# A change to a kernel

A Trainium2 kernel in raw Bass for eight cores. Each change is traced through the code before it is run; then its result is given, and at the end why.

## The inputs

From the reference program:

~~~python
kernel_name = 'mk_seq_postln_d1_jaxref_2048_37e4fd'
def setup_inputs(seed: int = 0):
    np.random.seed(seed)
    _w = jnp.asarray
    def _L0_attn_setup():
        import jax, jax.numpy as jnp
        import numpy as np
        D_MODEL = 2048
        HEADS = 16
        HEAD_DIM = D_MODEL // HEADS
        key = jax.random.key(seed)
        k1, k2, k3 = jax.random.split(key, 3)
        B, S = (1, 2048)
        x = jax.random.normal(k1, (B, S, D_MODEL), dtype=jnp.float32)
        Wqkv_w = jax.random.normal(k2, (D_MODEL + 2 * HEAD_DIM, D_MODEL), dtype=jnp.float32) * D_MODEL ** (-0.5)
        Wqkv_b = jnp.zeros((D_MODEL + 2 * HEAD_DIM,), dtype=jnp.float32)
        out_w = jax.random.normal(k3, (D_MODEL, D_MODEL), dtype=jnp.float32) * D_MODEL ** (-0.5)
        out_b = jnp.zeros((D_MODEL,), dtype=jnp.float32)
        return {'x': x, 'Wqkv_w': Wqkv_w, 'Wqkv_b': Wqkv_b, 'out_w': out_w, 'out_b': out_b}
    _L0_attn_in = _L0_attn_setup()
    def _L0_ffn_setup():
        import jax, jax.numpy as jnp
        import numpy as np
        N_HEAD = 16
        N_EMBD = 2048
        R = 8
        HEAD_DIM = N_EMBD // N_HEAD
        D_STD = HEAD_DIM - R
        THRESHOLD = 0.1
        B, T = (4, 1024)
        key = jax.random.key(seed)
        k1, k2, k3, k4, k5 = jax.random.split(key, 5)
        fused_dim = 2 * N_HEAD * D_STD + N_EMBD + 2 * N_HEAD * R
        x = jax.random.normal(k1, (B, T, N_EMBD), dtype=jnp.float32)
        Wa = jax.random.normal(k2, (N_EMBD, fused_dim), dtype=jnp.float32) * 0.02
        Wp = jax.random.normal(k3, (N_EMBD, N_EMBD), dtype=jnp.float32) * 0.02
        w_std = jax.random.uniform(k4, (N_HEAD,), dtype=jnp.float32, minval=0.3, maxval=0.7)
        w_rec = jax.random.uniform(k5, (N_HEAD,), dtype=jnp.float32)
        return {'x': x, 'Wa': Wa, 'Wp': Wp, 'w_std': w_std, 'w_rec': w_rec}
    _L0_ffn_in = _L0_ffn_setup()
    _d = {
        "L0_attn_x": _L0_attn_in["x"],
        "L0_attn_Wqkv_w": _L0_attn_in["Wqkv_w"],
        "L0_attn_Wqkv_b": _L0_attn_in["Wqkv_b"],
        "L0_attn_out_w": _L0_attn_in["out_w"],
        "L0_attn_out_b": _L0_attn_in["out_b"],
        "L0_ffn_Wa": _L0_ffn_in["Wa"],
        "L0_ffn_Wp": _L0_ffn_in["Wp"],
        "L0_ffn_w_std": _L0_ffn_in["w_std"],
        "L0_ffn_w_rec": _L0_ffn_in["w_rec"],
    }
    _x0 = _d["L0_attn_x"]
    _d["L0_attn_x"] = jax.random.normal(jax.random.fold_in(jax.random.key(seed), 1), (8, 2048, 2048), dtype=_x0.dtype)
    del _x0
    return _d
~~~

## The kernel

This version passes the check below. Parts that the changes do not touch are left out, as marked.

~~~python
import math
import contextlib
from collections import deque
import numpy as np
import concourse.bass as bass
import concourse.mybir as mybir
from concourse.bass_utils import run_bass_kernel_spmd
F32 = mybir.dt.float32
BF16 = mybir.dt.bfloat16
AF = mybir.ActivationFunctionType
ALU = mybir.AluOpType
AX = mybir.AxisListType
S = 2048
D = 2048
H = 16
NCH = D // 128
NJ = S // 128
NW = S // 512
# ... lines 19 to 24 left out
WS0 = B0 + 65536
WV0 = WS0 + 3 * 4096
X0 = WV0 + 8192
class Prog:
    def __init__(self, nc):
# ... lines 30 to 35 stand in the diff
    def do(self, eng, fn, waits=(), inc=None, inc_by=1):
        flat = []
        for t in waits:
            if t is None:
                continue
            if isinstance(t, list):
                flat.extend(x for x in t if x is not None)
# ... lines 43 to 45 left out
        if inc is not None:
            self.sem(inc)
            self.counts[inc] += inc_by
            tokv = (inc, self.counts[inc])
        self.items[eng].append((fn, flat, inc, inc_by))
        return tokv
    def pe(self, fn, waits=(), inc=True):
        return self.do("tensor", fn, waits=waits, inc="mm" if inc else None)
    def ve(self, fn, waits=()):
        return self.do("vector", fn, waits=waits, inc="ve")
    def ac(self, fn, waits=()):
        return self.do("scalar", fn, waits=waits, inc="ac")
    def gp(self, fn, waits=()):
        return self.do("gpsimd", fn, waits=waits, inc="gp")
    def dma(self, eng, sem, out_ap, in_ap, waits=(), **kw):
        def fn(e, out_ap=out_ap, in_ap=in_ap, kw=kw):
            return e.dma_start(out_ap, in_ap, **kw)
        return self.do(eng, fn, waits=waits, inc=sem, inc_by=16)
    def emit(self):
        nc = self.nc
        with contextlib.ExitStack() as es:
            handles = {n: es.enter_context(nc.semaphore(n)) for n in self.counts}
            with nc.Block() as block:
                for eng_name in ENGINES:
# ... lines 70 to 72 left out
                    def body(eng, items=items):
                        waited = {}
                        for fn, waits, inc, inc_by in items:
                            for (sname, val) in waits:
                                if waited.get(sname, 0) < val:
# ... lines 78 to 91 left out
STEPS = head_steps()
NST = len(STEPS)
WIN_END = [max(i for i, s in enumerate(STEPS) if s[0] == w) for w in range(NW)]
WIN_BEG = [min(i for i, s in enumerate(STEPS) if s[0] == w) for w in range(NW)]
def pieces(w, kind, chunk):
    if kind == "full":
        return [(chunk, 0, 0, 512), (chunk + 1, 0, 512, 512)]
    if kind == "a":
        return [(chunk, 0, 0, 512), (chunk + 1, 128, 512, 384)]
    return [(chunk, 256, 0, 256), (chunk + 1, 384, 256, 128)]
def build_program():
    nc = bass.Bass("TRN2", target_bir_lowering=False)
    x_d = nc.dram_tensor("x", [S, D], F32, kind="ExternalInput")
    xT_d = nc.dram_tensor("xT", [NW, 128, NCH, 512], F32, kind="ExternalInput")
# ... lines 106 to 122 stand in the diff
    cpos = [CONST0]
    def const(name, shape, dt):
        size = 4 if dt == F32 else 2
        for n in shape[1:]:
            size *= n
        off = cpos[0]
        cpos[0] += (size + 31) // 32 * 32
        assert cpos[0] <= A0
        return at(name, shape, dt, off)
    bqk = const("bqk_sb", [128, 18], F32)
    bqs = const("bqs", [128, H], F32)
    bv = const("bv_sb", [128, 128], F32)
    strip = const("strip", [128, 224], BF16)
    csel = const("csel_sb", [128, H], F32)
    wrecb = const("wrec_sb", [128, H], F32)
    colk = const("colk", [128, H], F32)
    colq = const("colq", [128, H], F32)
# ... lines 140 to 146 stand in the diff
    lnm = [const(f"lnm{i}", [128, 1], F32) for i in range(2)]
    lms = [const(f"lms{i}", [128, 1], F32) for i in range(2)]
    lvar = [const(f"lvar{i}", [128, 1], F32) for i in range(2)]
    lrec = [const(f"lrec{i}", [128, 1], F32) for i in range(2)]
    linv = [const(f"linv{i}", [128, 1], F32) for i in range(2)]
    bufA = at("bufA", [128, H * S], BF16, A0)
    bufB = at("bufB", [128, H * S], BF16, B0)
    ws = [at(f"ws{i}", [128, NCH * 128], BF16, WS0 + 4096 * i) for i in range(3)]
    wk1 = at("wk1", [128, NCH * 128], BF16, WV0)
    wv1 = at("wv1", [128, NCH * 128], BF16, WV0 + 4096)
    wv2 = at("wv2", [128, NCH * 256], BF16, WV0)
    def row(name, off, cols, dt):
        return at(name, [128, cols], dt, X0 + off)
    kT = row("kT", 0, S, BF16)
    v1 = row("v1", 4096, S, BF16)
    q1 = [row(f"q1_{i}", 8192 + 4096 * i, S, BF16) for i in range(2)]
    pt1 = [row(f"pt1_{i}", 16384 + 2048 * i, 1024, BF16) for i in range(4)]
    acc1 = row("acc1", 32768, 1024, F32)
    hi1 = row("hi1", 36864, 512, BF16)
    lo1 = row("lo1", 37888, 512, BF16)
    cf1 = [row(f"cf1_{i}", 38912 + 2048 * i, 512, F32) for i in range(5)]
    cf1.append(row("cf1_5", 55296, 512, F32))
    rb1 = [row(f"rb1_{i}", 49152 + 2048 * i, 512, F32) for i in range(2)]
    r41 = row("r41", 53248, 512, F32)
# ... lines 171 to 177 stand in the diff
    pt2 = [row(f"pt2_{i}", 28672 + 2048 * i, 1024, BF16) for i in range(4)]
    acc2 = row("acc2", 36864, 1024, F32)
    hi2 = row("hi2", 40960, 512, BF16)
    lo2 = row("lo2", 41984, 512, BF16)
    cf2 = [row(f"cf2_{i}", 43008 + 2048 * i, 512, F32) for i in range(5)]
    rb2 = [row("rb2", 53248, 512, F32)]
    r42 = row("r42", 55296, 512, F32)
# ... lines 185 to 188 left out
    pj = [ps("pj0", 512), ps("pj1", 512)]
    c_ps = ps("c_ps", 512)
    l_ps = ps("l_ps", 512)
    banks = [pj[0][:, :], pj[1][:, :], s_ps[0][:, 0:512], s_ps[0][:, 512:1024],
             s_ps[1][:, 0:512], s_ps[1][:, 512:1024], c_ps[:, :], l_ps[:, :]]
    bank_free = [None] * 8
    pj_free = [None, None]
    pj_turn = [0]
    def next_pj():
        b = pj_turn[0] % 2
        pj_turn[0] += 1
        return b
# ... lines 201 to 206 left out
    def load_x(w, parts):
        n = NCH // parts
        for i in range(parts):
            t = P.dma("gpsimd", f"xt{w}_{i}", xT3[:, i * n:(i + 1) * n, w * 512:(w + 1) * 512],
# ... lines 211 to 213 left out
    tok_wk = P.dma("gpsimd", "lwk", wk1[:, :], wq_d[16, :, :])
    load_x(0, 4)
    tok_wv = P.dma("gpsimd", "lwv", wv1[:, :], wq_d[17, :, :])
    ws_tok = [None] * 3
    ws_tok[0] = P.dma("gpsimd", "ws0", ws[0][:, :], wq_d[0, :, :])
    load_x(1, 2)
    load_x(2, 2)
# ... lines 221 to 226 stand in the diff
    t0 = P.ve(lambda v: v.tensor_scalar_max(csel[:, :], csel[:, :], 1e-8), waits=[tok_cs])
    tok_m01 = P.ve(lambda v: v.tensor_single_scalar(m01[:, :], wrecb[:, :], 0.1, ALU.is_gt),
                   waits=[tok_wr])
    tok_ck = P.ac(lambda s: s.activation(colk[:, :], csel[:, :], AF.Sqrt), waits=[t0])
    tok_cq = P.ac(lambda s: s.mul(colq[:, :], colk[:, :], ISQ), waits=[tok_ck])
    def gen_proj(lhs, rhs, waits_of, evac, free_after=None):
        b = next_pj()
        tok = None
        for c in range(NCH):
            wt = waits_of(c)
            if c == 0:
                wt = wt + [pj_free[b]]
            tok = P.pe(lambda t, c=c, b=b: t.matmul(pj[b][:, :], lhs(c), rhs(c),
                                                    start=(c == 0), stop=(c == NCH - 1)),
                       waits=wt, inc=(c == NCH - 1))
            if c == NCH - 1:
                pj_free[b] = evac(pj[b], tok)
                if free_after is not None:
                    free_after(tok)
            yield 1.0
    def run(gen):
        for _ in gen:
# ... lines 249 to 264 stand in the diff
            self.pt_pe = [None] * 4
            self.pt_ve = [None] * 4
            self.c_free = None
            self.cf_ok = {}
            self.cf_free = [None] * len(cf)
            self.hl_src_read = None
            self.hl_free = None
            self.hi_ok = None
            self.lo_ok = None
            self.fold_ok = None
            self.l_tok = {}
            self.r_tok, self.ro_tok = {}, {}
            self.rb_ok = {}
            self.rb_free = [None] * len(rb)
            self.norm_tok = {}
# ... lines 280 to 285 left out
        def feed(self, target):
            while self.used < target:
                cost = next(self.stream, None) if self.stream is not None else None
                if cost is None:
                    self.stream = None
                    cost = target - self.used
                self.used += cost
                while self.inserts and self.inserts[0][0] <= self.used:
                    self.inserts.popleft()[1]()
        def insert(self, after, fn):
# ... lines 296 to 324 stand in the diff
            if i == 0:
                self.shift(h)
            sp = s_ps[g % 2]
            q, k = self.qbuf(h), self.kbuf(h)
            pcs = pieces(w, kind, chunk)
            def mm(t):
                last = None
                for (c, q0, o, n) in pcs:
                    last = t.matmul(sp[:, o:o + n], k[:, c * 128:(c + 1) * 128],
                                    q[:, w * 512 + q0:w * 512 + q0 + n], start=True, stop=True)
                return last
            self.s_tok[g] = P.pe(mm, waits=[self.q_ok[(h, w)], self.k_ok[(h, chunk // 4)],
                                            self.exp_tok.get(g - 2)] +
                                 ([bank_free[2 + 2 * (g % 2)], bank_free[3 + 2 * (g % 2)]]
# ... lines 339 to 344 left out
            self.exp_tok[g] = P.ac(lambda s: s.activation(pt[:, 0:n], sp[:, 0:n], AF.Exp,
                                                          bias=mbias[h % 2][:, :]),
                                   waits=[self.s_tok[g], self.mb_ok[h], self.pt_pe[b],
                                          self.pt_ve[b]] + (self.first_pt if g < 4 else []))
            ok = self.exp_tok[g]
            if kind != "full":
                step = pcs[1][2]
                blk = pt[:, 0:2 * step].rearrange("p (b n) -> p b n", b=2)[:, :, 0:128]
                ok = P.gp(lambda g_: g_.affine_select(
                    out=blk, in_=blk, pattern=[[0, 2], [1, 128]], compare_op=ALU.is_ge,
                    fill=0.0, base=0, channel_multiplier=-1), waits=[ok])
            self.p_ok[g] = ok
            self.sums(g)
        def sums(self, g):
            h, i = g // NST, g % NST
            w, kind, chunk = STEPS[i]
# ... lines 361 to 364 left out
            if w == 0:
# ... lines 366 to 370 left out
                else:
                    t1 = P.ve(lambda v: v.tensor_add(acc[:, 768:1024], acc[:, 768:1024],
                                                     pt[:, 0:256]), waits=[ok, self.acc_ok])
# ... lines 374 to 386 left out
            elif kind == "full":
                t = P.ve(lambda v: v.tensor_add(acc[:, :], acc[:, :], pt[:, :]),
                         waits=[ok, self.acc_ok])
            elif kind == "a":
                P.ve(lambda v: v.tensor_add(acc[:, 0:512], acc[:, 0:512], pt[:, 0:512]),
                     waits=[ok, self.acc_ok])
                t = P.ve(lambda v: v.tensor_add(acc[:, 640:1024], acc[:, 640:1024],
                                                pt[:, 512:896]))
            else:
                P.ve(lambda v: v.tensor_add(acc[:, 256:512], acc[:, 256:512], pt[:, 0:256]),
                     waits=[ok, self.acc_ok])
                t = P.ve(lambda v: v.tensor_add(acc[:, 896:1024], acc[:, 896:1024],
                                                pt[:, 256:384]))
            self.acc_ok = t
            self.pt_ve[g % 4] = t
            if i == WIN_END[w]:
                if w > 0:
                    t = P.ve(lambda v: v.tensor_add(acc[:, 0:512], acc[:, 0:512],
                                                    acc[:, 512:1024]), waits=[t])
                self.fold_ok = t
        def split_hi(self, w):
            src = self.acc[:, 512:1024] if w == 0 else self.acc[:, 0:512]
            self.hi_ok = P.ac(lambda s: s.copy(self.hi[:, :], src),
                              waits=[self.fold_ok, self.hl_free])
        def split_lo(self, w):
            src = self.acc[:, 512:1024] if w == 0 else self.acc[:, 0:512]
            self.lo_ok = P.ve(lambda v: v.tensor_sub(self.lo[:, :], src, self.hi[:, :]),
                              waits=[self.hi_ok, self.fold_ok, self.hl_free])
# ... lines 415 to 447 stand in the diff
            pt = self.pt[g % 4]
            pcs = pieces(w, kind, chunk)
            beg, end = i == WIN_BEG[w], i == WIN_END[w]
            def mm(t):
                last = None
                for n_, (c, q0, o, n) in enumerate(pcs):
                    last = t.matmul(c_ps[:, q0:q0 + n], self.vbuf(h)[:, c * 128:(c + 1) * 128],
                                    pt[:, o:o + n], start=(beg and n_ == 0),
                                    stop=(end and n_ == 1))
                return last
            t = P.pe(mm, waits=[self.p_ok[g], self.v_ok[(h, chunk)], self.v_ok[(h, chunk + 1)]] +
                     ([self.c_free, bank_free[6]] if beg else []))
# ... lines 460 to 468 stand in the diff
            h, i = g // NST, g % NST
# ... lines 470 to 481 stand in the diff
            for g in range(n):
                h, i = g // NST, g % NST
                if g + 1 < n:
                    self.scores(g + 1)
                if i in WIN_END:
                    self.split_hi(WIN_END.index(i))
                self.side(g)
                self.feed(target(h, i))
                self.values(g)
                if i in self.L_AT:
# ... lines 492 to 507 stand in the diff
        ws_tok[n % 3] = P.dma("gpsimd", f"ws{n % 3}", ws[n % 3][:, :], src, waits=[tok_free])
    def q1_group(h, w):
        wt = ws[h % 3]
        lw = ws_tok[h % 3]
        def evac(b, tok):
            at1.q_ok[(h, w)] = P.ac(lambda s: s.activation(
                q1[h % 2][:, w * 512:(w + 1) * 512], b[:, :], AF.Identity,
                bias=bqs[:, h:h + 1], scale=ISQ),
                waits=[tok, tok_bqs, at1.s_done.get((h - 2, w))])
            return at1.q_ok[(h, w)]
        def after(tok):
            if w == NW - 1 and h + 3 < H:
                load_ws(h + 3, wq_d[h + 3, :, :], tok)
            if w == NW - 1 and h == H - 1:
                at1.proj_end = tok
        return gen_proj(lambda c: wt[:, c * 128:(c + 1) * 128], lambda c: xt(c, w),
                        lambda c: [lw, tok_x[(w, c)]], evac, after)
    def k1_group(w):
        def evac(b, tok):
            t = P.ac(lambda s: s.activation(kT[:, w * 512:(w + 1) * 512], b[:, :], AF.Identity,
                                            bias=bqk[:, 16:17]), waits=[tok] + tok_small)
# ... lines 529 to 533 left out
    def v1_group(w):
        b = next_pj()
        t = None
        for j in range(4):
            def mm(te, j=j):
                last = None
                for c in range(NCH):
                    s0 = c * S + w * 512 + j * 128
                    last = te.matmul(pj[b][:, j * 128:(j + 1) * 128], bufB[:, s0:s0 + 128],
                                     wv1[:, c * 128:(c + 1) * 128],
                                     start=(c == 0), stop=(c == NCH - 1))
                return last
            t = P.pe(mm, waits=[tok_wv, tok_x[(w, NCH - 1)], pj_free[b]])
        o = 4 * w * 128
        t = P.ve(lambda v: v.tensor_add(
            v1[:, o:o + 512].rearrange("p (j f) -> p j f", j=4),
            pj[b][:, :].rearrange("p (j f) -> p j f", j=4),
            bv[:, :].unsqueeze(1).broadcast_to([128, 4, 128])), waits=[t] + tok_small)
        for j in range(4):
# ... lines 553 to 564 stand in the diff
        for h in range(1, H):
            for w in range(2 if h == 1 else 0, NW):
# ... lines 567 to 581 stand in the diff
        state = {"zrel": [None] * 4, "sq": None}
        def next_bank():
            b = turn[0] % 8
            turn[0] += 1
            return b
        def heads(b, j, ew, hs, waits, inc):
            def mm(t):
                last = None
                for h in hs:
                    last = t.matmul(banks[b], ctx[:, h * S + j * 128:h * S + (j + 1) * 128],
                                    wbuf[:, (ew * H + h) * 512:(ew * H + h + 1) * 512],
                                    start=(h == 0), stop=(h == H - 1))
                return last
            return P.pe(mm, waits=waits, inc=inc)
        def load_z(j, waits):
            ztok[j % 4] = P.dma("sync", f"zl{j % 4}", zs[j % 4][:, :],
                                resid[j * 128:(j + 1) * 128, :], waits=waits)
        def add_bias(j):
            if bias_tok is not None:
                z = zs[j % 4]
                ztok[j % 4] = P.gp(lambda g: g.tensor_add(z[:, :], z[:, :], bo[:, :]),
                                   waits=[ztok[j % 4], bias_tok])
        def evict(b, j, ew, tok):
# ... lines 605 to 607 left out
            t = P.ve(lambda v: v.scalar_tensor_tensor(zc, banks[b], 1.0, zc, op0=ALU.mult,
                                                      op1=ALU.add, accum_out=cs[:, ew:ew + 1]),
                     waits=[tok, ztok[j % 4]])
# ... lines 611 to 619 left out
        def layernorm(j):
            e = j % 2
            z = zs[j % 4]
            cs, cq = cols(j)
            a = P.ve(lambda v: v.reduce_sum(lsum[e][:, :], cs[:, :], axis=AX.X),
                     waits=[state[("stt", j)]])
            a = P.ve(lambda v: v.tensor_scalar_mul(lnm[e][:, :], lsum[e][:, :], -1.0 / D),
                     waits=[a])
            a = P.ve(lambda v: v.tensor_scalar(lms[e][:, :], lnm[e][:, :], lnm[e][:, :], EPS,
                                               op0=ALU.mult, op1=ALU.subtract), waits=[a])
            q = P.ve(lambda v: v.reduce_sum(lsq[e][:, :], cq[:, :], axis=AX.X),
                     waits=[state[("sq", j)]])
            a = P.ve(lambda v: v.scalar_tensor_tensor(lvar[e][:, :], lsq[e][:, :], 1.0 / D,
                                                      lms[e][:, :], op0=ALU.mult,
                                                      op1=ALU.subtract), waits=[a, q])
            a = P.ve(lambda v: v.reciprocal(lrec[e][:, :], lvar[e][:, :]), waits=[a])
            a = P.ac(lambda s: s.activation(linv[e][:, :], lrec[e][:, :], AF.Sqrt), waits=[a])
# ... lines 637 to 644 stand in the diff
                for j in range(4):
                    heads(bs[j], j, 0, range(H - 1),
# ... lines 647 to 656 stand in the diff
                for j in range(4):
                    evict(bs[j], j, 0, ts[j])
            else:
                for j in range(4):
                    t = heads(bs[j], j, ew, range(H), [w_tok[ew], bank_free[bs[j]]], True)
                    evict(bs[j], j, ew, t)
                    if ew == 3:
                        state[("pe", j)] = t
        for j in range(4):
            state["pe"] = state[("pe", j)]
            layernorm(j)
            if j + 4 < NJ:
                load_z(j + 4, state["zrel"][j])
                add_bias(j + 4)
        for j in range(4, NJ):
            for ew in range(4):
                b = next_bank()
                t = heads(b, j, ew, range(H), [bank_free[b]], True)
                evict(b, j, ew, t)
                state["pe"] = t
            layernorm(j)
            if j + 4 < NJ:
                load_z(j + 4, state["zrel"][j % 4])
                add_bias(j + 4)
# ... lines 681 to 701 stand in the diff
        jb = j % 2
        tok_store = P.dma("sync", f"st{j % 4}", x2_d[j * 128:(j + 1) * 128, :], z[:, :],
                          waits=[tok])
        tok_bf = P.ac(lambda s: s.copy(x2bf[jb][:, :], z[:, :]),
                      waits=[tok, st1["tp"][jb]])
        st1["tp"][jb] = P.dma(
            "sync", f"tp{jb}",
            bufA[:, :].rearrange("p (c s) -> p c s", c=NCH)[:, :, j * 128:(j + 1) * 128],
            x2bf[jb][:, :].rearrange("p (c f) -> p c f", c=NCH),
# ... lines 711 to 722 stand in the diff
    def slot(h, which):
        return (2 * h + which) % 3
    blend_ok = {}
    def blend(h):
# ... lines 727 to 729 left out
        a = P.ve(lambda v: v.tensor_sub(lt, kt, qt),
                 waits=[ws_tok[slot(h, 0)], ws_tok[slot(h, 1)], tok_m01, blend_ok.get(h - 1)])
        a = P.ve(lambda v: v.tensor_scalar_mul(lt, lt, m01[:, h:h + 1]), waits=[a])
        P.ve(lambda v: v.tensor_add(qt, qt, lt), waits=[a])
        blend_ok[h] = P.ve(lambda v: v.tensor_sub(kt, kt, lt), waits=[a])
    def x2_waits(w):
        return [x2t_ok[4 * w + j] for j in range(4)]
    zguard = {("q", 0): zrel1[0], ("k", 0): zrel1[0], ("k", 1): zrel1[2], ("q", 1): zrel1[3]}
    vguard = [zrel1[1], zrel1[1] + zrel1[2], zrel1[2]]
    def qk2_group(h, w, kind):
# ... lines 740 to 743 left out
        def evac(b, tok):
            prev = at2.s_done.get((h - 2, w if kind == "q" else NW - 1))
            t = P.ac(lambda s: s.activation(buf[:, w * 512:(w + 1) * 512], b[:, :], AF.Copy,
                                            scale=col[:, h:h + 1]),
                     waits=[tok, tok_cq, prev] + zguard[(kind, h % 2)])
# ... lines 749 to 762 left out
    def v2_pair(g, t0):
        b = next_pj()
        tok = None
        for n in range(2 * NCH):
            tt, c = n // NCH, n % NCH
            s0 = c * S + (t0 + tt) * 128
            wt = [tok_wv2[0], x2t_ok[t0 + tt]] + ([pj_free[b]] if n == 0 else [])
            tok = P.pe(lambda t, tt=tt, c=c, s0=s0: t.matmul(
                pj[b][:, tt * 256:(tt + 1) * 256], bufA[:, s0:s0 + 128],
                wv2[:, c * 256:(c + 1) * 256], start=(c == 0), stop=(c == NCH - 1)),
                waits=wt, inc=(n == 2 * NCH - 1))
            if n == 2 * NCH - 1:
                for i in range(2):
                    h = 2 * g + i
                    src = pj[b][:, :].rearrange("p (t f) -> p t f", t=2)[:, :, i * 128:(i + 1) * 128]
                    dst = v2[h % 3][:, t0 * 128:(t0 + 2) * 128].rearrange("p (t f) -> p t f", t=2)
                    te = P.ve(lambda v, src=src, dst=dst: v.tensor_copy(dst, src),
                              waits=[tok, at2.pv_done.get(h - 3)] + vguard[h % 3])
                    at2.v_ok[(h, t0)] = te
                    at2.v_ok[(h, t0 + 1)] = te
                pj_free[b] = te
                if t0 == NJ - 2 and g + 1 < H // 2:
                    tok_wv2[0] = P.dma("gpsimd", "lwk", wv2[:, :], wv_d[g + 1, :, :], waits=[tok])
            yield 0.5
    blend(0)
    for w in range(3):
        run(qk2_group(0, w, "q"))
    for w in range(3):
        run(qk2_group(0, w, "k"))
    for t in range(0, 12, 2):
        run(v2_pair(0, t))
    run(qk2_group(0, 3, "q"))
# ... lines 795 to 802 stand in the diff
            for kind in ("q", "k"):
# ... lines 804 to 811 stand in the diff
                        yield u
    at2.stream = stream2()
    def begin2(h):
        return 384.0 * (h // 2) + (128.0 if h % 2 else 0.0)
    def lead2(h):
        return 36.0 if h % 2 else 0.0
    def target2(h, i):
        a = begin2(h) + lead2(h)
# ... lines 820 to 827 stand in the diff
        bank_free[4 + i] = at2.exp_tok[n1 - 1]
    bank_free[6] = at2.c_free
    ztok[0] = ztok[1] = ztok[2] = ztok[3] = None
    stored = [None] * 4
    def finish2(j, z, tok):
# ... lines 833 to 839 stand in the diff
    P.emit()
    root.close()
    return nc
_NC_CACHE = None
def kernel(L0_attn_x, L0_attn_Wqkv_w, L0_attn_Wqkv_b, L0_attn_out_w, L0_attn_out_b,
           L0_ffn_Wa, L0_ffn_Wp, L0_ffn_w_std, L0_ffn_w_rec):
    global _NC_CACHE
    if _NC_CACHE is None:
        _NC_CACHE = build_program()
    nc = _NC_CACHE
    f = np.float32
    x = np.ascontiguousarray(np.asarray(L0_attn_x, dtype=f))
    wqkv = np.asarray(L0_attn_Wqkv_w, dtype=f)
    bqkv = np.asarray(L0_attn_Wqkv_b, dtype=f)
    wout = np.asarray(L0_attn_out_w, dtype=f)
    wa = np.asarray(L0_ffn_Wa, dtype=f)
    wp = np.asarray(L0_ffn_Wp, dtype=f)
    wstd = np.asarray(L0_ffn_w_std, dtype=f)
    wrec = np.asarray(L0_ffn_w_rec, dtype=f)
    def chunked(a):
        n = a.shape[1]
        return np.ascontiguousarray(
            a.reshape(NCH, 128, n).transpose(1, 0, 2)).reshape(128, NCH * n)
    wqT = wqkv.T
    woT = wout.T
    nstd = H * 120
    heads = []
    for h in range(H):
        q = np.concatenate([wa[:, h * 120:(h + 1) * 120],
                            wa[:, 5888 + h * 8:5888 + (h + 1) * 8]], axis=1)
        k = np.concatenate([wa[:, nstd + h * 120:nstd + (h + 1) * 120],
                            wa[:, 6016 + h * 8:6016 + (h + 1) * 8]], axis=1)
        heads.append(np.stack([chunked(q), chunked(k)]))
    base = {
# ... lines 874 to 886 stand in the diff
    }
    in_maps = []
    for b in range(8):
        m = dict(base)
        m["x"] = np.ascontiguousarray(x[b])
        m["xT"] = np.ascontiguousarray(
            x[b].T.reshape(NCH, 128, NW, 512).transpose(2, 1, 0, 3))
        in_maps.append(m)
    res = run_bass_kernel_spmd(nc, in_maps, core_ids=list(range(8)))
    out = np.stack([res.results[b]["out"] for b in range(8)], axis=0).astype(np.float32)
    return out
~~~

## The check

Each version is built for the chip and then run in the instruction-level simulator with its race detector on. The run must end, and the outputs must be finite and agree with the reference within bounds. A version can fail by a data race, a semaphore race, a deadlock, NaN or inf, wrong values, a read of memory that it has not written, or a refusal by the build. The simulator fills memory that was never written with NaN and refuses most reads of bytes that still belong to an earlier tile.

## Change 1, to the kernel above

~~~diff
--- before.py
+++ after.py
@@ -30,6 +30,8 @@
         self.nc = nc
         self.items = {e: [] for e in ENGINES}
         self.counts = {}
+    def tok(self, name):
+        return (name, self.counts[name])
     def sem(self, name):
         self.counts.setdefault(name, 0)
         return name
@@ -106,17 +108,16 @@
     wq_d = nc.dram_tensor("wq", [18, 128, NCH * 128], F32, kind="ExternalInput")
     bqk_d = nc.dram_tensor("bqk", [128, 18], F32, kind="ExternalInput")
     bv_d = nc.dram_tensor("bv", [128, 128], F32, kind="ExternalInput")
-    wo_d = nc.dram_tensor("wo", [4, 128, H * 512], F32, kind="ExternalInput")
+    wo_d = nc.dram_tensor("wo", [4, H, 128, 512], F32, kind="ExternalInput")
     bo_d = nc.dram_tensor("bo", [128, D], F32, kind="ExternalInput")
     wqk_d = nc.dram_tensor("wqk", [H, 2, 128, NCH * 128], F32, kind="ExternalInput")
     wv_d = nc.dram_tensor("wv", [H // 2, 128, NCH * 256], F32, kind="ExternalInput")
-    wp_d = nc.dram_tensor("wp", [4, 128, H * 512], F32, kind="ExternalInput")
+    wp_d = nc.dram_tensor("wp", [4, H, 128, 512], F32, kind="ExternalInput")
     csel_d = nc.dram_tensor("csel", [128, H], F32, kind="ExternalInput")
     wrec_d = nc.dram_tensor("wrecb", [128, H], F32, kind="ExternalInput")
     out_d = nc.dram_tensor("out", [S, D], F32, kind="ExternalOutput")
     x2_d = nc.dram_tensor("x2_res", [S, D], F32, kind="Internal")
     rr_d = nc.dram_tensor("rr_res", [2 * H, NW, 512], F32, kind="Internal")
-    mx_d = nc.dram_tensor("mx_res", [2 * H, 128], F32, kind="Internal")
     P = Prog(nc)
     def at(name, shape, dt, off):
         return nc.alloc_sbuf_tensor_at(name, shape, dt, offset=off)
@@ -140,7 +141,7 @@
     m01 = const("m01", [128, H], F32)
     ltmp = const("ltmp", [128, NCH * 8], F32)
     mhat = [const(f"mhat{i}", [128, 1], F32) for i in range(2)]
-    mrow = const("mrow", [128, 128], F32)
+    identf = const("identf", [128, 128], F32)
     mbias = [const(f"mbias{i}", [128, 1], F32) for i in range(2)]
     lsum = [const(f"lsum{i}", [128, 1], F32) for i in range(2)]
     lsq = [const(f"lsq{i}", [128, 1], F32) for i in range(2)]
@@ -171,7 +172,7 @@
     zs = [row(f"z{i}", 8192 * i, D, F32) for i in range(4)]
     x2bf = [row(f"x2bf{i}", 32768 + 4096 * i, D, BF16) for i in range(2)]
     sqs = row("sqs", 40960, 512, F32)
-    bo = row("bo_sb", 43008, D, F32)
+    bo = at("bo_sb", [128, D], F32, WV0)
     k2 = [row("k2_0", 0, S, BF16), row("k2_1", 20480, S, BF16)]
     q2 = [row("q2_0", 4096, S, BF16), row("q2_1", 24576, S, BF16)]
     v2 = [row(f"v2_{i}", 8192 + 4096 * i, S, BF16) for i in range(3)]
@@ -221,6 +222,10 @@
     load_x(3, 2)
     for i in (1, 2):
         ws_tok[i] = P.dma("gpsimd", f"ws{i}", ws[i][:, :], wq_d[i, :, :])
+    t0 = P.gp(lambda g: g.memset(identf[:, :], 0.0))
+    tok_ident = P.gp(lambda g: g.affine_select(
+        out=identf[:, :], in_=identf[:, :], pattern=[[-1, 128]], compare_op=ALU.not_equal,
+        fill=1.0, base=0, channel_multiplier=1), waits=[t0])
     t0 = P.ve(lambda v: v.memset(strip[:, :], 0.0))
     tok_strip = P.ve(lambda v: v.memset(strip[:, 96:128], 1.0), waits=[t0])
     tok_bqs = P.ve(lambda v: v.tensor_scalar_mul(bqs[:, :], bqk[:, 0:H], ISQ), waits=tok_small)
@@ -249,16 +254,20 @@
             pass
     class Att:
         def __init__(self, tag, row0, kbuf, qbuf, vbuf, ctx, pt, acc, hi, lo, cf, rb, r4,
-                     bc_at, norm_at, rb_tail):
+                     bc_at, norm_at, bc_at_last, norm_at_last, rb_last,
+                     cf_last):
             self.tag, self.row0 = tag, row0
-            self.bc_at, self.norm_at, self.rb_tail = bc_at, norm_at, rb_tail
+            self.bc_at, self.norm_at, self.norm_at_last = bc_at, norm_at, norm_at_last
+            self.bc_at_last = bc_at_last
+            self.rb_last, self.cf_last = rb_last + [r4], cf_last
+            self.rb_last_free, self.cf_last_free = [], []
             self.kbuf, self.qbuf, self.vbuf, self.ctx = kbuf, qbuf, vbuf, ctx
             self.pt, self.acc, self.hi, self.lo = pt, acc, hi, lo
             self.cf, self.rb, self.r4 = cf, rb, r4
             self.k_ok, self.q_ok, self.v_ok = {}, {}, {}
             self.s_done = {}
             self.pv_done = {}
-            self.mb_ok, self.mh_out, self.mh_in = {}, {}, {}
+            self.mb_ok, self.mh_ok = {}, {}
             self.s_tok = {}
             self.exp_tok = {}
             self.p_ok = {}
@@ -296,29 +305,28 @@
             self.inserts.append((self.used + after, fn))
             self.inserts = deque(sorted(self.inserts, key=lambda e: e[0]))
         def stats(self, h):
-            b = next_pj()
+            b = pj_turn[0] % 2
             q, k = self.qbuf(h), self.kbuf(h)
             e = h % 2
             tm = P.pe(lambda t: t.matmul(pj[b][:, 0:S // 8], q[:, 0:S:16], k[:, 0:S:8],
                                          start=True, stop=True),
                       waits=[self.q_ok[(h, w)] for w in range(NW)] +
                             [self.k_ok[(h, w)] for w in range(NW)] + [pj_free[b]])
-            tr = P.ve(lambda v: v.reduce_max(mhat[e][:, :], pj[b][:, 0:S // 8], axis=AX.X),
-                      waits=[tm, self.mh_out.get(h - 2)])
-            pj_free[b] = tr
-            r = self.row0 + h
-            self.mh_out[h] = P.dma("sync", f"{self.tag}mo{e}", mx_d[r:r + 1, :], mhat[e][:, :],
-                                   waits=[tr])
-            self.mh_in[h] = P.dma("sync", "mi", mrow[:, :],
-                                  mx_d[r:r + 1, :].broadcast_to([128, 128]),
-                                  waits=[self.mh_out[h], self.mb_ok.get(h - 1)])
+            self.mh_ok[h] = P.ve(lambda v: v.reduce_max(mhat[e][:, :], pj[b][:, 0:S // 8],
+                                                        axis=AX.X), waits=[tm])
+            pj_free[b] = self.mh_ok[h]
         def shift(self, h):
             if h in self.mb_ok:
                 return
+            b = pj_turn[0] % 2
             e = h % 2
-            self.mb_ok[h] = P.ve(lambda v: v.reduce_max(mbias[e][:, :], mrow[:, :], axis=AX.X,
-                                                        negate=True),
-                                 waits=[self.mh_in[h], self.exp_tok.get((h - 1) * NST - 1)])
+            tm = P.pe(lambda t: t.matmul(pj[b][:, 0:128], mhat[e][:, :].broadcast_to([128, 128]),
+                                         identf[:, :], start=True, stop=True),
+                      waits=[self.mh_ok[h], tok_ident, pj_free[b]])
+            self.mb_ok[h] = P.ve(lambda v: v.reduce_max(mbias[e][:, :], pj[b][:, 0:128],
+                                                        axis=AX.X, negate=True),
+                                 waits=[tm, self.exp_tok.get((h - 1) * NST - 1)])
+            pj_free[b] = self.mb_ok[h]
         def scores(self, g):
             h, i = g // NST, g % NST
             w, kind, chunk = STEPS[i]
@@ -415,33 +423,58 @@
             self.hl_src_read = self.lo_ok
         def lsum(self, h, w):
             band = strip[:, 96 - 32 * w:224 - 32 * w]
+            end = NW - 1 if h < H - 1 else NW - 2
             def mm(t):
                 t.matmul(l_ps[:, :], band, self.hi[:, :], start=(w == 0), stop=False)
-                return t.matmul(l_ps[:, :], band, self.lo[:, :], start=False, stop=(w == NW - 1))
+                return t.matmul(l_ps[:, :], band, self.lo[:, :], start=False, stop=(w == end))
             self.l_tok[h] = P.pe(mm, waits=[self.hi_ok, self.lo_ok, tok_strip] +
                                  ([self.r_tok.get(h - 1), bank_free[7]] if w == 0 else []))
             self.hl_free = self.l_tok[h]
         def recip(self, h):
-            self.r_tok[h] = P.ve(lambda v: v.reciprocal(self.r4[:, :], l_ps[:, :]),
+            n = 128 if h < H - 1 else 96
+            self.r_tok[h] = P.ve(lambda v: v.reciprocal(self.r4[0:n, :], l_ps[0:n, :]),
                                  waits=[self.l_tok[h], self.ro_tok.get(h - 1)])
-            self.ro_tok[h] = P.dma("sync", f"{self.tag}ro", rr_d[self.row0 + h, :, :],
-                                   self.r4[0:128:32, :], waits=[self.r_tok[h]])
-        def bcast(self, h, w, rb=None):
+            self.ro_tok[h] = P.dma("sync", f"{self.tag}ro", rr_d[self.row0 + h, 0:n // 32, :],
+                                   self.r4[0:n:32, :], waits=[self.r_tok[h]])
+        def rbuf(self, h, w):
+            if h == H - 1:
+                return self.rb_last[w], None
             n = (h * NW + w) % len(self.rb)
-            rb = rb or self.rb[n]
+            return self.rb[n], n
+        def cbuf(self, h, w):
+            if h == H - 1 and self.cf_last[w] is not None:
+                return self.cf_last[w], None
+            n = (h * NW + w) % len(self.cf)
+            return self.cf[n], n
+        def bcast(self, h, w):
+            rb, n = self.rbuf(h, w)
+            free = self.rb_free[n] if n is not None else self.rb_last_free
             self.rb_ok[(h, w)] = P.dma("sync", f"{self.tag}bc{w}", rb[:, :],
                                        rr_d[self.row0 + h, w:w + 1, :].broadcast_to([128, 512]),
-                                       waits=[self.ro_tok[h], self.rb_free[n]])
-        def norm(self, h, w, rb=None):
-            n = (h * NW + w) % len(self.rb)
-            m = (h * NW + w) % len(self.cf)
-            rb = rb or self.rb[n]
+                                       waits=[self.ro_tok[h], free])
+        def norm(self, h, w):
+            rb, n = self.rbuf(h, w)
+            cf, m = self.cbuf(h, w)
             t = P.ve(lambda v: v.tensor_mul(self.ctx[:, h * S + w * 512:h * S + (w + 1) * 512],
-                                            self.cf[m][:, :], rb[:, :]),
+                                            cf[:, :], rb[:, :]),
                      waits=[self.rb_ok[(h, w)], self.cf_ok[(h, w)]] + self.ctx_guard)
-            self.rb_free[n] = t
-            self.cf_free[m] = t
+            if n is not None:
+                self.rb_free[n] = t
+            if m is not None:
+                self.cf_free[m] = t
             self.norm_tok[(h, w)] = t
+        def tail(self):
+            h, w = H - 1, NW - 1
+            ones = strip[:, 96:97].broadcast_to([128, 128])
+            def mm(t):
+                t.matmul(l_ps[:, :], ones, self.hi[:, :], start=True, stop=False)
+                return t.matmul(l_ps[:, :], ones, self.lo[:, :], start=False, stop=True)
+            t = P.pe(mm, waits=[self.hi_ok, self.lo_ok, self.r_tok[h]])
+            for i in range(NW - 1):
+                self.norm(h, i)
+            self.rb_ok[(h, w)] = P.ve(lambda v: v.reciprocal(self.r4[:, :], l_ps[:, :]),
+                                      waits=[t, self.ro_tok[h]])
+            self.norm(h, w)
         def values(self, g):
             h, i = g // NST, g % NST
             w, kind, chunk = STEPS[i]
@@ -460,9 +493,10 @@
             self.pt_pe[g % 4] = t
             self.pv_done[h] = t
             if end:
-                m = (h * NW + w) % len(self.cf)
-                self.c_free = P.ac(lambda s: s.copy(self.cf[m][:, :], c_ps[:, :]),
-                                   waits=[t, self.cf_free[m]])
+                cf, m = self.cbuf(h, w)
+                self.c_free = P.ac(lambda s: s.copy(cf[:, :], c_ps[:, :]),
+                                   waits=[t, self.cf_free[m] if m is not None else
+                                          self.cf_last_free])
                 self.cf_ok[(h, w)] = self.c_free
         L_AT = {4: 0, 6: 1, 12: 2}
         def side(self, g):
@@ -470,12 +504,19 @@
             if i in WIN_END:
                 self.split_lo(WIN_END.index(i))
             if h > 0:
+                norm_at = self.norm_at if h < H - 1 else self.norm_at_last
+                bc_at = self.bc_at if h < H - 1 else self.bc_at_last
                 if i == 1:
                     self.recip(h - 1)
-                if i in self.norm_at:
-                    self.norm(h - 1, self.norm_at[i])
-                if i in self.bc_at:
-                    self.bcast(h - 1, self.bc_at[i])
+                if i in norm_at:
+                    self.norm(h - 1, norm_at[i])
+                if i in bc_at:
+                    self.bcast(h - 1, bc_at[i])
+            if h == H - 1:
+                if i == 14:
+                    self.recip(h)
+                    for w in range(NW - 1):
+                        self.bcast(h, w)
         def run(self, target):
             n = H * NST
             self.scores(0)
@@ -492,16 +533,10 @@
                     self.lsum(h, self.L_AT[i])
                 if i == 0 and h > 0:
                     self.lsum(h - 1, 3)
-        def tail(self):
-            self.lsum(H - 1, 3)
-            self.recip(H - 1)
-            for w in range(NW):
-                self.bcast(H - 1, w, self.rb_tail[w])
-            for w in range(NW):
-                self.norm(H - 1, w, self.rb_tail[w])
     at1 = Att("a1", 0, lambda h: kT, lambda h: q1[h % 2], lambda h: v1, bufA, pt1, acc1, hi1,
               lo1, cf1, rb1, r41, {3: 0, 4: 1, 6: 2, 7: 3}, {6: 0, 7: 1, 9: 2, 10: 3},
-              rb1 + [row("rt1_0", 32768, 512, F32), row("rt1_1", 34816, 512, F32)])
+              {3: 0, 4: 1, 7: 2, 9: 3}, {6: 0, 8: 1, 10: 2, 12: 3},
+              [row(f"rl1_{i}", 24576 + 2048 * i, 512, F32) for i in range(3)], [None] * NW)
     def xt(c, w):
         return bufB[:, c * S + w * 512:c * S + (w + 1) * 512]
     def load_ws(n, src, tok_free):
@@ -553,12 +588,15 @@
             for h in range(H):
                 at1.v_ok[(h, 4 * w + j)] = t
         pj_free[b] = t
+    kv_end = [None]
     for w in range(NW):
         run(k1_group(w))
         v1_group(w)
         run(q1_group(0, w))
+    kv_end[0] = P.tok("mm")
     at1.stats(0)
     run(q1_group(1, 0))
+    at1.shift(0)
     run(q1_group(1, 1))
     at1.used = 32.0
     def stream1():
@@ -567,15 +605,15 @@
                 for u in q1_group(h, w):
                     yield u
                 if w == NW - 1:
-                    at1.insert(8.0, lambda h=h: at1.stats(h))
-                    at1.insert(30.0, lambda h=h: at1.shift(h))
+                    at1.insert(7.0, lambda h=h: at1.stats(h))
+                    at1.insert(11.5, lambda h=h: at1.shift(h))
                     yield 0.0
     at1.stream = stream1()
     LEAD1 = 36.0
     def target1(h, i):
         return 64.0 * h + LEAD1 + 64.0 * (i + 1) / NST
     ztok = [None] * 4
-    ztok[3] = P.dma("sync", "zl3", zs[3][:, :], x_d[3 * 128:4 * 128, :])
+    tok_bo = P.dma("sync", "bo", bo[:, :], bo_d[:, :], waits=[kv_end[0], at1.v_ok[(0, NJ - 1)]])
     at1.run(target1)
     def outproj(att, ctx, wbuf, w_tok, resid, first_z, zfree, bias_tok, finish):
         turn = [0]
@@ -637,8 +675,6 @@
             a = P.ve(lambda v: v.tensor_scalar(z[:, :], z[:, :], lnm[e][:, :], linv[e][:, :],
                                                op0=ALU.add, op1=ALU.mult), waits=[a])
             state["zrel"][j % 4] = finish(j, z, a)
-        for j in first_z:
-            load_z(j, zfree)
         for ew in range(4):
             bs = [next_bank() for _ in range(4)]
             if ew == 0:
@@ -647,10 +683,10 @@
                           [att.norm_tok[(H - 2, NW - 1)], w_tok[0], bank_free[bs[j]]], False)
                     if j == 0:
                         att.tail()
-                        bank_free[7] = att.r_tok[H - 1]
-                        if bias_tok is not None:
-                            bias_tok = bias_tok()
-                        for jj in (3, 0, 1, 2):
+                        for jj in first_z:
+                            load_z(jj, zfree + [att.norm_tok[(H - 1, NW - 2)]])
+                        bank_free[7] = att.rb_ok[(H - 1, NW - 1)]
+                        for jj in range(4):
                             add_bias(jj)
                 ts = [heads(bs[j], j, 0, [H - 1], [att.norm_tok[(H - 1, NW - 1)]], True)
                       for j in range(4)]
@@ -681,21 +717,18 @@
         return state["zrel"], state["pe"]
     zsum4 = [const(f"zs4_{i}", [128, 4], F32) for i in range(4)]
     zsq4 = [const(f"zq4_{i}", [128, 4], F32) for i in range(4)]
-    wo_tok = [P.dma("gpsimd", f"big{ew}", bufB[:, ew * H * 512:(ew + 1) * H * 512],
-                    wo_d[ew, :, :], waits=[at1.proj_end]) for ew in range(4)]
+    wo_tok = [P.dma("gpsimd", f"big{ew}",
+                    bufB[:, ew * H * 512:(ew + 1) * H * 512].rearrange("p (h e) -> p h e", h=H),
+                    wo_d[ew, :, :, :].rearrange("h p e -> p h e"), waits=[at1.proj_end]) for ew in range(4)]
     load_ws(0, wqk_d[0, 0, :, :], at1.proj_end)
     load_ws(1, wqk_d[0, 1, :, :], at1.proj_end)
     load_ws(2, wqk_d[1, 0, :, :], at1.proj_end)
-    tok_wv2 = [P.dma("gpsimd", "lwk", wv2[:, :], wv_d[0, :, :], waits=[at1.proj_end])]
     n1 = H * NST
     for i in (0, 1):
         bank_free[i] = pj_free[i]
         bank_free[2 + i] = at1.exp_tok[n1 - 2]
         bank_free[4 + i] = at1.exp_tok[n1 - 1]
     bank_free[6] = at1.c_free
-    def load_bo():
-        return P.dma("sync", "bo", bo[:, :], bo_d[:, :],
-                     waits=[at1.norm_tok[(H - 1, w)] for w in range(NW)])
     x2t_ok = [None] * NJ
     st1 = {"bf": [None, None], "tp": [None, None]}
     def finish1(j, z, tok):
@@ -711,12 +744,14 @@
             waits=[tok_bf], transpose=True)
         x2t_ok[j] = st1["tp"][jb]
         return [tok_store, tok_bf]
-    zrel1, c1_end = outproj(at1, bufA, bufB, wo_tok, x_d, [0, 1, 2],
-                            [at1.pv_done[H - 1], at1.acc_ok], load_bo, finish1)
+    zrel1, c1_end = outproj(at1, bufA, bufB, wo_tok, x_d, range(4),
+                            [at1.pv_done[H - 1], at1.acc_ok], tok_bo, finish1)
+    tok_wv2 = [P.dma("gpsimd", "lwk", wv2[:, :], wv_d[0, :, :], waits=[P.tok("gp")])]
     at2 = Att("a2", H, lambda h: k2[h % 2], lambda h: q2[h % 2], lambda h: v2[h % 3], bufB, pt2,
               acc2, hi2, lo2, cf2, rb2, r42, {3: 0, 5: 1, 7: 2, 9: 3}, {5: 0, 7: 1, 9: 2, 11: 3},
-              rb2 + [row("rt2_0", 36864, 512, F32), row("rt2_1", 38912, 512, F32),
-                     row("rt2_2", 40960, 512, F32)])
+              {3: 0, 6: 1, 8: 2, 10: 3}, {6: 0, 8: 1, 10: 2, 12: 3},
+              [row(f"rl2_{i}", 2048 * i, 512, F32) for i in range(3)],
+              [None, row("cl2", 12288, 512, F32), None, None])
     at2.ctx_guard = [c1_end]
     at2.first_pt = zrel1[0] + zrel1[1] + zrel1[2] + zrel1[3]
     pj_free[0], pj_free[1] = bank_free[0], bank_free[1]
@@ -795,8 +830,9 @@
     run(qk2_group(0, 3, "k"))
     at2.inserts.clear()
     at2.stats(0)
-    for t in range(12, NJ, 2):
-        run(v2_pair(0, t))
+    run(v2_pair(0, 12))
+    at2.shift(0)
+    run(v2_pair(0, 14))
     blend(1)
     def stream2():
         for h in range(1, H):
@@ -804,8 +840,8 @@
                 for w in range(NW):
                     for u in qk2_group(h, w, kind):
                         yield u
-            at2.insert(8.0, lambda h=h: at2.stats(h))
-            at2.insert(32.0, lambda h=h: at2.shift(h))
+            at2.insert(7.0, lambda h=h: at2.stats(h))
+            at2.insert(11.5, lambda h=h: at2.shift(h))
             if h % 2 == 0:
                 for t in range(0, NJ, 2):
                     for u in v2_pair(h // 2, t):
@@ -820,8 +856,9 @@
         b = begin2(h + 1) + lead2(h + 1)
         return a + (b - a) * (i + 1) / NST
     at2.run(target2)
-    wp_tok = [P.dma("gpsimd", f"big{ew}", bufA[:, ew * H * 512:(ew + 1) * H * 512],
-                    wp_d[ew, :, :], waits=[at2.proj_end]) for ew in range(4)]
+    wp_tok = [P.dma("gpsimd", f"big{ew}",
+                    bufA[:, ew * H * 512:(ew + 1) * H * 512].rearrange("p (h e) -> p h e", h=H),
+                    wp_d[ew, :, :, :].rearrange("h p e -> p h e"), waits=[at2.proj_end]) for ew in range(4)]
     for i in (0, 1):
         bank_free[i] = pj_free[i]
         bank_free[2 + i] = at2.exp_tok[n1 - 2]
@@ -833,7 +870,7 @@
         stored[j % 4] = P.dma("sync", f"st{j % 4}", out_d[j * 128:(j + 1) * 128, :], z[:, :],
                               waits=[tok])
         return [stored[j % 4]]
-    outproj(at2, bufB, bufA, wp_tok, x2_d, [0, 1, 2, 3],
+    outproj(at2, bufB, bufA, wp_tok, x2_d, range(4),
             [at2.pv_done[H - 1], at2.acc_ok], None, finish2)
     P.do("sync", lambda e: None, waits=stored)
     P.do("gpsimd", lambda e: None, waits=stored)
@@ -874,13 +911,13 @@
         "wq": np.stack([chunked(wqT[:, e * 128:(e + 1) * 128]) for e in range(18)]),
         "bqk": np.ascontiguousarray(bqkv.reshape(18, 128).T),
         "bv": np.ascontiguousarray(np.broadcast_to(bqkv[17 * 128:18 * 128][None, :], (128, 128))),
-        "wo": np.stack([chunked(woT[:, e * 512:(e + 1) * 512]) for e in range(4)]),
+        "wo": np.ascontiguousarray(woT.reshape(H, 128, 4, 512).transpose(2, 0, 1, 3)),
         "bo": np.ascontiguousarray(
             np.broadcast_to(np.asarray(L0_attn_out_b, dtype=f)[None, :], (128, D))),
         "wqk": np.stack(heads),
         "wv": np.stack([chunked(wa[:, 3840 + g * 256:3840 + (g + 1) * 256])
                         for g in range(H // 2)]),
-        "wp": np.stack([chunked(wp[:, e * 512:(e + 1) * 512]) for e in range(4)]),
+        "wp": np.ascontiguousarray(wp.reshape(H, 128, 4, 512).transpose(2, 0, 1, 3)),
         "csel": np.concatenate([np.broadcast_to(wstd[None, :], (120, H)),
                                 np.broadcast_to(wrec[None, :], (8, H))], axis=0).copy(),
         "wrecb": np.ascontiguousarray(np.broadcast_to(wrec[None, :], (128, H))),
~~~

### Trace

1. Hunks in order.
- `Prog.tok` returns the current count of a semaphore.
- `wo_d`/`wp_d` become `[4, H, 128, 512]`; `mx_d` goes.
- `mrow` becomes `identf`, same size; `bo` moves to `WV0`.
- `identf` is built on gpsimd.
- `Att` gains last-head tables, `rb_last`, `cf_last` and two empty free lists.
- `stats`/`shift` use a PE matmul in place of the DRAM round trip.
- `lsum`, `recip`, `bcast`, `norm`, `tail`, `values`, `side` treat head 15 separately.
- Phase 1: `kv_end`, `at1.shift(0)`, inserts at 7.0 and 11.5; early `zl3` goes, `tok_bo` comes.
- `outproj`: z loads follow the tail; `bank_free[7]` is `rb_ok[(15,3)]`.
- `wv2` load moves after `outproj`; at2 tables; weight DMAs rearranged; host packing.

2. Weights. `woT.reshape(H,128,4,512).transpose(2,0,1,3)` puts `woT[h*128+p, ew*512+e]` at `[ew,h,p,e]`. The DMA reads it as `h p e -> p h e` into `(h e)` columns, which `heads` reads at `(ew*H+h)*512`. `wp` is the same. Both sides are 128 x 16 x 512; the fp32 to bf16 cast is issued from gpsimd, as the Trainium skill's DMA page requires. About 2048 runs over 16 engines is 128 each. Closed.

3. Identity. Memset 0, then `not_equal` on `p - i` with fill 1.0 leaves ones on the diagonal. The second instruction waits `t0`, and every `shift` waits `tok_ident`. The matmul gives `out[m,n] = sum_k mhat[k]*I[k,n] = mhat[n]` on all 128 partitions, both operands fp32, the stationary one a zero-step free dimension. `reduce_max(..., negate=True)` over 128 columns then gives the same bias as before. Values hold.

4. Does `b = pj_turn[0] % 2` without advancing hit an open accumulation? `gen_proj` calls `next_pj` with its first matmul, so during a group the expression names the other bank. In stream1, head h's w=3 group ends, the insert is recorded, and after 7 units `stats` fires with c=0..6 issued; `shift` fires at 12 units, of 16. Both use the idle bank and wait `pj_free[b]`; the next group takes that bank and its c=0 matmul waits `pj_free[b] = mb_ok`. For `v2_pair`, 0.5 per matmul means 14 and 23 of 32: again mid-group. Between groups both halves are closed. Closed by `pj_free[b] = self.mb_ok[h]`.

5. Is `stats` always before `shift` in `scores`? With 20 steps (windows of 2, 4, 6, 8; `head_steps` is left out, but `L_AT` fits), head 1 has stats at 71 and shift at 75.5, against target 96.8 before its first score. Head 15: 967 and 971.5 against 992.8. In at2, if `used` starts at 0, head 1: 135 and 139.5 against 155.8; head 3: 519 and 523.5 against 539.8; head 15: 2823 and 2827.5 against 2843.8. Ordered.

6. `mhat[e]` loses its DMA reader guard. The new reader is the shift matmul of head h-2 on PE. `reduce_max` of head h waits its own later `tm`; the skill's TensorE page says matmuls complete in program order, so the older read is over. `mbias[e]` waits `exp_tok[(h-1)*NST-1]`, the last exp of head h-2. For at2 head 0 the get is None, but PE waited `bank_free` exp tokens of at1 first. Closed.

7. `bo` at `WV0` is 8192 bytes over `wk1`+`wv1`. `kv_end` is the mm count after `q1_group(0,3)`, past the last K and V matmuls. Does `wv2` overwrite it too early? Its DMA now waits `P.tok("gp")` taken after `outproj`, which counts `add_bias(15)`, the last reader. Closed. `v2_pair` reads `tok_wv2[0]`, assigned before it runs.

8. Head 15 row sums. `lsum` w=0,1,2 at i=4,6,12, stop at w=2; bands fill rows 0..95 with sums and leave rows 96..127 zero. `recip` at i=14 uses `n=96`, so no 1/0. The DMA writes rr rows 0..2 from `r4[0:96:32]`, and only w 0..2 are broadcast. `lsum(h-1,3)` still runs at i=0 for head 14 and `recip` at i=1, waited by `r_tok`. Tail: `ones` is column 96, value 1; the matmul waits `r_tok[15]`, so the old l_ps read is over, and fills all partitions. `reciprocal` into `r4` waits `ro_tok[15]`, the DMA that reads r4. `norm(15,3)` uses `rb_last[3] = r4` and waits `rb_ok`. Right values.

9. Nothing in the diff fills `rb_last_free` or `cf_last_free`. Is anything unordered?
- at1 `rl1`: bytes 24576..30720, between pt1 (ends 24576) and acc1 (32768); the old z3 load is gone. No earlier user among the printed rows.
- at2 `rl2`: 0..6144, over `k2_0` and `q2_0` of head 14. `bcast(15,w)` waits `ro_tok[15]`, which waits `r_tok[15]`, which waits `l_tok[15]`, a PE token at i=12 of head 15, after every score of head 14. Ordered through the chain.
- `cl2`: 12288..14336 in `v2_1`. Head 15 uses v2_0, head 14 v2_2; v2_1 was head 13's. The ACT copy waits `t`, the PV matmul at i=5 of head 15, after all of head 13's. Ordered.

10. cf slots. at1 has 6: (15,0..3) take 0..3, last held by (13,2), (13,3), (14,0), (14,1); the last two are normed at i=6 and 8, before windows end at 11 and 19. at2 has 5: (15,1) would take slot 1 of (14,0), normed only at 6 while window 1 ends at 5; `cl2` replaces it. (15,2) takes slot 2 of (14,1), normed at 8, before 11; (15,3) slot 3 of (14,2), normed at 10. Good. The rb slots: at2 bcast at 6, 8, 10 follow the norm at the same step; at1 bcast(14,2) at 7 follows norm 0 at 6, and bcast 3 at 9 follows norm 1 at 8.

11. Semaphores. `bc{w}` is raised for head 15 only after `ro_tok[15]`, and DVE passed norm(14,3) at i=12 before that recip, so head 14's waits are met. `ro` is guarded by `ro_tok.get(h-1)`. No two in flight share a count.

12. z loads. z0..z3 cover 0..32768. They wait `pv_done`, `acc_ok` and `norm_tok[(15,2)]`; norms 0..2 read rl1, rl2 and cl2 in DVE order, and norm 3 reads r4 at 53248 or 55296 and a cf slot above 32768. `x2bf` over acc1, hi1, lo1 and cf1_0 is written after a DVE token later than all norms, and the reciprocal waited the PE read of hi/lo. `bank_free[7]` is that l_ps read. The open bank 0 group and tail's bank 7 differ.

13. Deadlock: each wait names a token made earlier in program order, so no cycle can form, the self-wait of gpsimd on `gp` included.

14. No fault was found. The riskiest new access is the broadcast into `rl2` over `k2_0`/`q2_0` with an empty free list, closed by `ro_tok[15]` through `waits=[self.l_tok[h], ...]`. What remains is a builder refusal of the zero-step stationary operands, on which the Trainium skill does not say. The forecast is a pass.

Verdict before the run: it passes the check (chance of passing: 88 in 100).

### Result

The version passed the check. It also gave the right result on a Trainium2 chip.

## Why change 1 passed

A near version failed with a data race:

~~~text
RaceCondition: Single-core race (core 0)
WRITE(rb1_1_98) without proper synchronization with prior op WRITE(rb1_1_98) that updates a1bc1 to 240, but this WRITE only waited on a1bc1 >= 224. Both are SDMA packets (numbered per (queue, engine) ring, over the whole run, in the order their producers registered them): prior is packets on HWDGE queue of SP (qSPDynamicHW) engines 0,1,2,3,4,5,6,7,8,9,10,11,12,13,14,15 (#77 on engine 0); current is packets on HWDGE queue of SP (qSPDynamicHW) engines 0,1,2,3,4,5,6,7,8,9,10,11,12,13,14,15 (#79 on engine 0): same ring (engine 0), but no packet from #77 up to (not including) #79 carries DMB or WB, [cut]
[cut]
~~~

From that version to this one (the hunks that bear on the fault; one other is left out):

~~~diff
--- before.py
+++ after.py
@@ -255,7 +255,9 @@
     class Att:
         def __init__(self, tag, row0, kbuf, qbuf, vbuf, ctx, pt, acc, hi, lo, cf, rb, r4,
-                     bc_at, norm_at, norm_at_last, rb_last, cf_last):
+                     bc_at, norm_at, bc_at_last, norm_at_last, rb_last,
+                     cf_last):
             self.tag, self.row0 = tag, row0
             self.bc_at, self.norm_at, self.norm_at_last = bc_at, norm_at, norm_at_last
+            self.bc_at_last = bc_at_last
             self.rb_last, self.cf_last = rb_last + [r4], cf_last
             self.rb_last_free, self.cf_last_free = [], []
@@ -504,10 +506,11 @@
             if h > 0:
                 norm_at = self.norm_at if h < H - 1 else self.norm_at_last
+                bc_at = self.bc_at if h < H - 1 else self.bc_at_last
                 if i == 1:
                     self.recip(h - 1)
                 if i in norm_at:
                     self.norm(h - 1, norm_at[i])
-                if i in self.bc_at:
-                    self.bcast(h - 1, self.bc_at[i])
+                if i in bc_at:
+                    self.bcast(h - 1, bc_at[i])
             if h == H - 1:
                 if i == 14:
@@ -533,6 +536,6 @@
     at1 = Att("a1", 0, lambda h: kT, lambda h: q1[h % 2], lambda h: v1, bufA, pt1, acc1, hi1,
               lo1, cf1, rb1, r41, {3: 0, 4: 1, 6: 2, 7: 3}, {6: 0, 7: 1, 9: 2, 10: 3},
-              {6: 0, 8: 1, 10: 2, 12: 3},
-              [row(f"rl1_{i}", 24576 + 2048 * i, 512, F32) for i in range(3)], None)
+              {3: 0, 4: 1, 7: 2, 9: 3}, {6: 0, 8: 1, 10: 2, 12: 3},
+              [row(f"rl1_{i}", 24576 + 2048 * i, 512, F32) for i in range(3)], [None] * NW)
     def xt(c, w):
         return bufB[:, c * S + w * 512:c * S + (w + 1) * 512]
@@ -747,7 +750,7 @@
     at2 = Att("a2", H, lambda h: k2[h % 2], lambda h: q2[h % 2], lambda h: v2[h % 3], bufB, pt2,
               acc2, hi2, lo2, cf2, rb2, r42, {3: 0, 5: 1, 7: 2, 9: 3}, {5: 0, 7: 1, 9: 2, 11: 3},
-              {6: 0, 8: 1, 10: 2, 12: 3},
+              {3: 0, 6: 1, 8: 2, 10: 3}, {6: 0, 8: 1, 10: 2, 12: 3},
               [row(f"rl2_{i}", 2048 * i, 512, F32) for i in range(3)],
-              [row(f"cl2_{i}", 12288 + 2048 * i, 512, F32) for i in range(4)])
+              [None, row("cl2", 12288, 512, F32), None, None])
     at2.ctx_guard = [c1_end]
     at2.first_pt = zrel1[0] + zrel1[1] + zrel1[2] + zrel1[3]
~~~

The easiest place to break is head 14's normalisation, which runs during head 15 on the later schedule `{6: 0, 8: 1, 10: 2, 12: 3}`. The code decides the case: `bcast` waits on `self.rb_free[n]`, and that name holds the slot's last reader only if the `norm` was recorded first.

`rb1` has two slots, so (14,1) and (14,3) share slot 1. The near version kept `bc_at` at `{3: 0, 4: 1, 6: 2, 7: 3}`. bcast(14,3) was therefore recorded at i=7, before norm(14,1) at i=8, and waited on the norm of (13,3).

The message agrees. Fifteen broadcasts of 16 bring `a1bc1` to 240, which is bcast(14,1). The second write had waited only for 224, head 13's count. It is likely bcast(14,3), two ring entries later (#77, #79), with bcast(14,2) between them.

The passing version selects `bc_at_last` for head 15. In at1, `{3: 0, 4: 1, 7: 2, 9: 3}` puts bcast 2 after norm 0 (i=6) and bcast 3 after norm 1 (i=8).

at2 has one slot, and its near table put bcast(14,1) at i=5, before norm 0 at i=6 (not run). `{3: 0, 6: 1, 8: 2, 10: 3}` works because `side` records the norm before the bcast of the same step.

The trace in hindsight. The forecast was right. Step 10 decided it: it checked the `rb` slots against both last-head tables and found each reuse recorded after its norm, the very order the near version lacked. Its slot counts recount correctly: at1 windows (15,0) to (15,3) take `cf` slots 0 to 3, and at2's (15,1) would share slot 1 with (14,0). 

Step 14 nevertheless called the `rl2` broadcast the riskiest access, whereas the near run failed on `rb1_1`. Its open doubt, the zero-step stationary operands, is settled by the build and by the right result on the chip. Steps 5 and 10 rest on windows of 2, 4, 6 and 8 steps, inferred because `head_steps` is left out.

To carry over. When a change delays the readers of rotating buffers for one iteration, recheck each refill against the new reader schedule, slot by slot, because a wait taken from a stored token covers only the reader already recorded.
